# A change to a kernel

A Trainium2 kernel in raw Bass. Each change is traced through the code before it is run; then its result is given, and at the end why.

## The inputs

The reference program's inputs, by name, type and shape:

~~~text
x: float32 [4, 512, 512]
fside_BxS2xS2_0: float32 [4, 512, 512]
ctx_1024: float32 [4, 512, 256]
L0_attn_w_qa: float32 [512, 384]
L0_attn_q_norm_w: float32 [384]
L0_attn_w_qb: float32 [384, 3072]
L0_attn_w_kva: float32 [512, 192]
L0_attn_kv_norm_w: float32 [128]
L0_attn_w_kvb: float32 [128, 4096]
L0_attn_w_o: float32 [2048, 512]
L0_ffn_router_w: float32 [8, 512]
L0_ffn_w1: float32 [8, 512, 128]
L0_ffn_w2: float32 [8, 128, 512]
L0_ffn_w3: float32 [8, 512, 128]
~~~

## The kernel

This version passes the check below. Parts that the changes do not touch are left out, as marked.

~~~python
import concourse.bass as bass
from concourse import mybir
from contextlib import ExitStack
import math
B, L, D = 4, 512, 512
P = 128
TB = L // P
NT = B * TB
DC = D // P
H, DN, DR, DV = 16, 128, 64, 128
QL, KVL = 384, 128
QC = QL // P
# ... lines 13 to 20 left out
def decoder_layer(nc, x, fside, ctxw, w_qa, q_norm_w, w_qb, w_kva, kv_norm_w, w_kvb, w_o,
# ... lines 22 to 30 left out
    x1_dram = nc.dram_tensor("x_after_attention", (B, L, D), fp32, kind="Internal").ap()
    with es:
# ... lines 33 to 37 left out
        banks = [es.enter_context(nc.psum_tensor(f"bank{i}", [P, 512], fp32)) for i in range(8)]
# ... lines 39 to 61 left out
        WA = take(2 * DC * AW, fp16)
        WQ = take(2 * QC * H * DN, fp16)
        WR = take(2 * QC * H * DR, fp16)
# ... lines 65 to 116 left out
        SA = take(DC * AW)
# ... lines 118 to 152 left out
        bankb = [b_[:, :].bitcast(bf16) for b_ in banks]
# ... lines 154 to 170 left out
        def kr(par, kind, tok, n):
            return at(arena16, place_of(par) + (CT_N + CN_N + kind * L + tok), n)
# ... lines 173 to 182 left out
        def qr(par, kind, tok, n):
            return QR[:, (par * 3 + kind) * L + tok:(par * 3 + kind) * L + tok + n]
# ... lines 185 to 196 left out
        def walk(pair):
            for i in range(NPAIR):
                n = i // 2 + TB
                pair(i, i & 1, first=(i == 0), last=(i == NPAIR - 1),
                     prep=(n, (n >> 2) & 1, n & 3) if n < NT else None,
                     ahead=n + 1 if i & 1 and n + 1 < NT else None)
# ... lines 203 to 205 left out
        WF = [take(TB * D) for _ in range(2)]
# ... lines 207 to 212 left out
        WC = [take(TB * INNER) for _ in range(2)]
# ... lines 214 to 218 left out
        QXT = [take(DC * L, bf16) for _ in range(2)]
        QWT = [take(DC * L, bf16) for _ in range(2)]
        assert place[0] <= XA_AT
        place[0] = XA_AT + TB * D
        SG = [take(TB * INNER) for _ in range(2)]
        AG = [take(TB * INNER) for _ in range(2)]
        assert place[0] <= prepared
        place[0] = prepared
        moe = place[0]
        NX.append(take(TB * D))
        HF = [take(TB * D) for _ in range(2)]
        assert place[0] <= XN_AT
        place[0] = XN_AT
        XB += [take(TB * D), XA]
        assert place[0] <= CH_AT
        place[0] = CH_AT
        RWN = take(D)
        RT = take(DC * E)
        AMT = [t[:, 0:32] for t in sm]
        AM = [t[:, 32:40] for t in sm]
        SS, RS = [t[:, 40:44] for t in sm], [t[:, 44:48] for t in sm]
        XM, WM = [t[:, 48:52] for t in sm], [t[:, 52:56] for t in sm]
        IV = [(t[:, 56:60], t[:, 86:90]) for t in sm]
        q6, qmv, qcar = [sm[0][:, 60:84], take(24)], sm[1][:, 60:68], sm[1][:, 68:69]
        pcar = sm[0][:, 84:85]
        qeps, qrs = sm[1][:, 70:74], sm[1][:, 74:78]
        place[0] = moe
        MXT = take(D)
        XT32, XTB = take(D), take(D, bf16)
        MSG = [take(E * FF) for _ in range(2)]
# ... lines 249 to 255 stand in the diff
        (wf_in, wc_in, w1_in, w3_in, w2_in, rw_in, w_cast) = (
            sem(n) for n in ("wf_in", "wc_in", "w1_in", "w3_in", "w2_in", "rw_in", "w_cast"))
        x_in = [sem(f"x_in{b}") for b in range(B - 1)]
        late_const = sem("late_const")
        q_stat, q_agg, q_var, q_rstd, q_norm = (sem(n) for n in ("q_stat", "q_agg", "q_var", "q_rstd", "q_norm"))
        c_t, c_max, c_own, c_pow, c_inv, c_bc = (sem(n) for n in ("c_t", "c_max", "c_own", "c_pow", "c_inv", "c_bc"))
        x_q, x_t, x_te, w_q, w_t, w_te = (sem(n) for n in ("x_q", "x_t", "x_te", "w_q", "w_t", "w_te"))
        qx_r, qw_r, v_bc, l_mm, l_out = (sem(n) for n in ("qx_r", "qw_r", "v_bc", "l_mm", "l_out"))
        w_row, x_own, w_own = (sem(n) for n in ("w_row", "x_own", "w_own"))
        act_s, act_m, wsb_made, x2_made = sem("act_s"), sem("act_m"), sem("wsb_made"), sem("x2_made")
        rt_t, rt_made = sem("rt_t"), sem("rt_made")
        m_stat, m_agg, m_var, m_rstd, m_norm, m_t, m_t32, m_tb = (
            sem(n) for n in ("m_stat", "m_agg", "m_var", "m_rstd", "m_norm", "m_t", "m_t32", "m_tb"))
        m_sc, m_own, m_dz, m_ez, m_w = (sem(n) for n in ("m_sc", "m_own", "m_dz", "m_ez", "m_w"))
        m_x, m_silu, m_h, m_ht, m_hte, m_y, m_out, y_out = (
            sem(n) for n in ("m_x", "m_silu", "m_h", "m_ht", "m_hte", "m_y", "m_out", "y_out"))
        LIN = ((D, 0), (INNER, 1))
        def batch_of(r, u):
            return r * 2 + u
        def layer_of(r, l, u):
            return r * 4 + (l * 2 + u)
        HALVES = [(r, l, u) for r in range(B // 2) for l in range(2) for u in range(2)]
        def preceding(h):
            k = HALVES.index(h)
            return HALVES[k - 1] if k > 0 else None
        def succeeding(h):
            r, l, u = h
# ... lines 283 to 288 stand in the diff
            return QX[u] if kind == 0 else (WF[u] if l == 0 else WC[u]).bitcast(bf16)[:, 0:TB * D]
        def load_weights(sp, u, l, b, after=None):
            w, s, done = ((fside, WF, wf_in), (ctxw, WC, wc_in))[l]
            if after is not None:
                sp.wait_ge(w_t, after * TB + TB)
                sp.wait_ge(done, 32)
            sp.dma_start(s[u].rearrange("p (t n) -> p t n", t=TB),
                         w[b].rearrange("(t p) n -> p t n", p=P)).then_inc(done, 16)
        def load_rows(sp, b):
            sp.wait_ge(xa_out, 16 * (b + 1))
            sp.dma_start(XB[b].rearrange("p (t n) -> p t n", t=TB),
                         x1_dram[b].rearrange("(t p) n -> p t n", p=P)).then_inc(x_in[b], 16)
        def first_loads(sp):
            for k in range(4):
                sp.wait_ge(pt_in[k], 32 * NPAIR)
            sp.wait_ge(qn_mm, 2 * NPAIR)
            sp.wait_ge(r_mm, NPAIR)
            sp.wait_ge(cn_made, NT)
            load_rows(sp, 0)
            for u in range(2):
                load_weights(sp, u, 0, batch_of(0, u))
            load_rows(sp, 1)
            load_rows(sp, 2)
        def later_sync(sp):
            sp.wait_ge(y_mm, NPAIR)
            for u in range(2):
                load_weights(sp, u, 1, batch_of(0, u))
            for c in range(DC):
                sp.dma_start(W1S.rearrange("p (c e f) -> p c e f", c=DC, e=E)[:, c],
                             w1[:, c * P:(c + 1) * P, :].rearrange("e p f -> p e f")).then_inc(w1_in, 16)
            sp.dma_start(RWN[0:E, :], router_w).then_inc(rw_in, 16)
            for c in range(DC):
                sp.dma_start(W3S.rearrange("p (c e f) -> p c e f", c=DC, e=E)[:, c],
# ... lines 322 to 333 left out
            def store(n):
                sp.wait_ge(m_out, n + 1)
                sp.dma_start(out.rearrange("b l n -> (b l) n")[n * P:(n + 1) * P, :], xall(n)).then_inc(y_out, 16)
            for n in range(0, NT):
# ... lines 338 to 340 left out
            store(NT - 2)
            store(NT - 1)
            sp.wait_ge(y_out, 16 * NT)
        def later_pool(pool):
# ... lines 345 to 350 left out
                pool.tensor_tensor(qrs, qeps, half, ALU.pow).then_inc(q_rstd, 1)
                root(r, 0, u)
            def gate_product(r, u):
                for t in range(TB):
                    pool.wait_ge(act_s, (r * 2 + u) * TB + t + 1)
                    pool.tensor_tensor(AG[u][:, t * INNER:(t + 1) * INNER],
                                       SG[u][:, t * INNER:(t + 1) * INNER],
                                       HF[u][:, t * D + INNER:(t + 1) * D], ALU.mult).then_inc(act_m, 1)
            def residual(r, u):
                pool.wait_ge(l_out, layer_of(r, 1, u) * TB + TB)
                pool.tensor_tensor(pcar, half[:, 0:1], half[:, 0:1], ALU.mult)
                X = XB[batch_of(r, u)]
                pool.tensor_tensor(X, X, HF[u], ALU.add).then_inc(x2_made, 1)
            for u in range(2):
                first_root(0, u)
            for r, l, u in HALVES:
                if l == 0:
                    gate_product(r, u)
                    root(r, 1, u)
                else:
                    if r + 1 < B // 2:
                        first_root(r + 1, u)
                    if r + 1 < B // 2 or u == 0:
                        residual(r, u)
            pool.wait_ge(x2_made, B)
            for e in range(E):
                last = pool.memset(IOTA[:, e:e + 1], float(e))
# ... lines 378 to 384 stand in the diff
            rstd_of(0)
            second(0)
            rstd_of(1)
            rstd_of(2)
            second(1)
            for n in range(1, NT - 2):
                rstd_of(n + 2)
                second(n + 1)
            second(NT - 1)
        def later_act(act):
            act.preload_act_table_set("silu_and_others")
            def cast(dst, src, loaded):
                act.wait_ge(loaded, DC * 16)
                act.activation(dst, src, ACT.Copy).then_inc(w_cast, 1)
            def rows_of(l, u, kind):
                return (NX[u] if l == 0 else AG[u]) if kind == 0 else HF[u]
            def rounded(r, l, u, kind):
                wid, li = LIN[l][0], layer_of(r, l, u)
                made, own = ((x_q, x_own), (w_q, w_own))[kind]
                stride = wid if kind == 0 else D
                rows, iv = rows_of(l, u, kind), IV[u][kind]
                act.wait_ge(own, li * 4 + 4)
                for t in range(TB):
                    w = rows[:, t * stride:t * stride + wid]
                    act.activation(w, w, ACT.Copy, bias=ROUND, scale=iv[:, t:t + 1]).then_inc(made, 1)
            def whole(r, l, u, kind):
                wid, li = LIN[l][0], layer_of(r, l, u)
                made, done = ((x_q, qx_r), (w_q, qw_r))[kind]
                stride = wid if kind == 0 else D
                rows = rows_of(l, u, kind)
                for t in range(TB):
                    act.wait_ge(made, li * TB + t + 1)
                    act.activation(rounded_rows(l, u, kind)[:, t * D:t * D + wid], rows[:, t * stride:t * stride + wid],
                                   ACT.Copy, bias=-ROUND).then_inc(done, 1)
            def transposed(r, l, u, kind):
                wid, li = LIN[l][0], layer_of(r, l, u)
                c = wid // P
                tr, te, dst = ((x_t, x_te, QXT), (w_t, w_te, QWT))[kind]
# ... lines 423 to 429 stand in the diff
                act.activation(WSB[u], banks[4 * u + 2][:, :], ACT.Copy).then_inc(wsb_made, 1)
            def silu(r, u):
                for t in range(TB):
                    act.wait_ge(l_out, layer_of(r, 0, u) * TB + t + 1)
                    act.activation(SG[u][:, t * INNER:(t + 1) * INNER], HF[u][:, t * D:t * D + INNER], ACT.Silu)\
                        .then_inc(act_s, 1)
            for h in HALVES:
                r, l, u = h
                prev = preceding(h)
                rounded(r, l, u, 0)
                whole(r, l, u, 0)
                rounded(r, l, u, 1)
                if prev is not None and prev[1] == 0:
                    silu(prev[0], prev[2])
                transposed(r, l, u, 0)
                whole(r, l, u, 1)
                output_scales(r, l, u)
                transposed(r, l, u, 1)
                if h == (0, 1, 0):
                    cast(W1B, W1S, w1_in)
                if h == (0, 1, 1):
# ... lines 451 to 456 stand in the diff
                act.activation(XT32, banks[0][:, :], ACT.Copy).then_inc(m_t32, 1)
            def silus(n):
                act.wait_ge(m_x, 2 * n + 1)
                if n >= 2:
                    act.wait_ge(m_h, n - 1)
# ... lines 462 to 473 stand in the diff
                k = [0]
                def link(ins):
                    k[0] += 1
                    assert k[0] <= per
                    ins.then_inc(sem_, 1)
                    dve.wait_ge(sem_, turn * per + k[0])
                return link
            def norm_stats(r, u, part):
                s = r * 2 + u
                if s < B - 1:
                    dve.wait_ge(x_in[s], 16)
                else:
                    dve.wait_ge(y_added, NPAIR)
                for t in range(part * TB // 2, (part + 1) * TB // 2):
                    last = dve.bn_stats(q6[u][:, 6 * t:6 * t + 6], xall(batch_of(r, u) * TB + t))
                last.then_inc(q_stat, 1)
            def norm_batch(r, u):
                s = r * 2 + u
                dve.wait_ge(q_stat, 2 * s + 2)
                dve.memset(qcar, 0.0)
                for t in range(TB):
                    last = dve.bn_aggr(qmv[:, 2 * t:2 * t + 2], q6[u][:, 6 * t:6 * t + 6])
                last.then_inc(q_agg, 1)
# ... lines 497 to 502 stand in the diff
                                      qmv[:, 2 * t:2 * t + 1], qrs[:, t:t + 1], ALU.subtract, ALU.mult)\
                        .then_inc(q_norm, 1)
            def scales(r, l, u, beside=None):
                wid, li = LIN[l][0], layer_of(r, l, u)
                c = wid // P
# ... lines 508 to 513 stand in the diff
                                      AX.X, ALU.max, apply_absolute_value=True).then_inc(c_bc, 1)
                dve.wait_ge(c_bc, li * 2 * TB + 2 * TB)
                for k in range(2):
                    last = dve.tensor_reduce(am[:, 4 * k:4 * k + c],
                                             AMT[u][:, 16 * k:16 * k + 16].rearrange("p (t c) -> p c t", c=4)[:, 0:c],
                                             AX.X, ALU.max)
                link(last)
                link(dve.tensor_scalar(am, am, 1e-6, None, ALU.max))
                link(dve.reciprocal(am[:, 4:4 + c], am[:, 4:4 + c]))
                dve.tensor_tensor(am[:, 0:c], am[:, 0:c], am[:, 4:4 + c], ALU.mult).then_inc(c_max, 1)
                if beside is not None:
                    norm_stats(*beside, 0)
                dve.wait_ge(c_pow, li + 1)
                link(dve.tensor_scalar(SS[u][:, 0:c], SS[u][:, 0:c], 1e-6, None, ALU.max))
                dve.reciprocal(RS[u][:, 0:c], SS[u][:, 0:c]).then_inc(c_inv, 1)
                if beside is not None:
                    norm_stats(*beside, 1)
            def quantise(r, l, u, kind):
                wid, li = LIN[l][0], layer_of(r, l, u)
                own_ = (x_own, w_own)[kind]
                vlink = chain(own_, li, 4)
                src = (NX[u] if l == 0 else AG[u]) if kind == 0 else (WF[u] if l == 0 else WC[u])
                dst, sc = ((src, XM[u]), (HF[u], WM[u]))[kind]
                m3 = src.rearrange("p (t n) -> p t n", t=TB)
                d3 = dst.rearrange("p (t n) -> p t n", t=TB)
                iv = IV[u][kind]
                dve.wait_ge(v_bc, li * 2 + 1 + kind)
                if l == 0 and kind == 1 and r > 0:
                    dve.wait_ge(x2_made, r * 2 - 1 + u)
                for t in range(TB):
                    last = dve.tensor_tensor(d3[:, t, 0:wid], m3[:, t, :], banks[4 * u + 2 + kind][:, 0:wid], ALU.mult)
                vlink(last)
                vlink(dve.tensor_reduce(sc, d3[:, :, 0:wid], AX.X, ALU.max, apply_absolute_value=True))
                vlink(dve.tensor_scalar(sc, sc, 1e-6, 1.0 / QMAX, ALU.max, ALU.mult))
                dve.reciprocal(iv, sc).then_inc(own_, 1)
            def outputs(r, l, u):
                li = layer_of(r, l, u)
                dve.wait_ge(wsb_made, li + 1)
                dve.wait_ge(qw_r, li * TB + TB)
                for t in range(TB):
                    dve.wait_ge(l_mm, li * TB + t + 1)
                    dve.scalar_tensor_tensor(out=HF[u][:, t * D:(t + 1) * D], in0=out_bank(u, t)[:, :],
                                             scalar=XM[u][:, t:t + 1], in1=WSB[u], op0=ALU.mult,
                                             op1=ALU.mult).then_inc(l_out, 1)
                if l == 1 and u == 1 and r + 1 == B // 2:
# ... lines 559 to 565 stand in the diff
                if prev is not None:
                    quantise(r, l, u, 0)
                quantise(r, l, u, 1)
                if prev is None:
                    scales(0, 0, 1)
                else:
                    outputs(*prev)
                    after = succeeding(prev)
                    if after is not None:
                        if after[1] == 0:
                            norm_batch(after[0], after[2])
                        scales(*after, beside=(1, after[2]) if after[0:2] == (0, 1) else None)
            outputs(*HALVES[-1])
            dve.wait_ge(x2_made, B)
            def stats(n):
# ... lines 581 to 597 stand in the diff
                link(dve.tensor_copy(SCO, banks[1][:, 0:E]))
                dve.memset(mcar2, 0.0)
                link(dve.max(MX, SCO))
                dve.tensor_tensor(DZ, MX[:, 1:2], MX[:, 0:1], ALU.subtract).then_inc(m_dz, 1)
                link(dve.max_index(IX, MX, SCO))
                link(dve.tensor_copy(IXF, IX))
                dve.wait_ge(m_ez, n + 1)
                link(dve.tensor_scalar(DEN, EZ, 1.0, None, ALU.add))
                link(dve.reciprocal(P1, DEN))
                link(dve.tensor_tensor(P2, P1, EZ, ALU.mult))
                dve.tensor_scalar(WV, IOTA, IXF[:, 0:1], P1, ALU.is_equal, ALU.mult)
                dve.tensor_scalar(WV2, IOTA, IXF[:, 1:2], P2, ALU.is_equal, ALU.mult).then_inc(m_w, 1)
                dve.wait_ge(m_w, 2 * n + 1)
                dve.tensor_tensor(WV, WV, WV2, ALU.add).then_inc(m_w, 1)
            def gate(n):
                dve.wait_ge(m_silu, n + 1)
                dve.wait_ge(m_x, 2 * n + 2)
                dve.wait_ge(m_w, 2 * n + 2)
                if not (n == 0):
                    dve.wait_ge(m_ht, 16 * n)
                for e in range(E):
                    o = (e % 4) * FF
                    last = dve.scalar_tensor_tensor(out=MH[:, e * FF:(e + 1) * FF],
                                                    in0=banks[4 + e // 4][:, o:o + FF], scalar=WV[:, e:e + 1],
                                                    in1=MSG[n % 2][:, e * FF:(e + 1) * FF], op0=ALU.mult, op1=ALU.mult)
                last.then_inc(m_h, 1)
            def add_out(n):
                dve.wait_ge(m_y, n + 1)
                dve.tensor_tensor(xall(n), banks[7][:, :], xall(n), ALU.add).then_inc(m_out, 1)
            dve.wait_ge(late_const, 1)
            dve.wait_ge(rt_t, 1)
            dve.tensor_copy(RT, banks[7][:, 0:DC * E]).then_inc(rt_made, 1)
            norm(0)
            route(0)
            norm(1)
            gate(0)
            norm(2)
            route(1)
            for n in range(1, NT - 2):
# ... lines 637 to 643 stand in the diff
            route(NT - 1)
            gate(NT - 1)
            add_out(NT - 2)
            add_out(NT - 1)
        def later_pe(pe, tail):
            def channels(r, l, u, kind):
                wid, li = LIN[l][0], layer_of(r, l, u)
                src = (NX[u] if l == 0 else AG[u]) if kind == 0 else (WF[u] if l == 0 else WC[u])
                if kind == 1:
                    pe.wait_ge(wf_in if l == 0 else wc_in, 32 * r + 32)
                for t in range(TB):
                    if kind == 1 and li >= 2:
                        pe.wait_ge(l_out, (li - 2) * TB + (1, 2, 4, 3)[t])
                    if kind == 0:
                        pe.wait_ge(q_norm if l == 0 else act_m, (r * 2 + u) * TB + t + 1)
                        pe.wait_ge(c_bc, li * 2 * TB + t + 1)
                    for q in range(wid // P):
                        last = pe.transpose(banks[4 * u + t][:, q * P:(q + 1) * P],
                                            src[:, t * wid + q * P:t * wid + (q + 1) * P], identf[:, :])
                    last.then_inc(c_t, 1)
            def spread(r, l, u):
                wid, li = LIN[l][0], layer_of(r, l, u)
                pe.wait_ge(c_inv, li + 1)
                for k, v in ((0, RS[u]), (1, SS[u])):
                    for q in range(wid // P):
                        last = pe.matmul(banks[4 * u + 2 + k][:, q * P:(q + 1) * P], v[:, q:q + 1].to_broadcast([P, P]),
                                         identf[:, :], start=True, stop=True)
# ... lines 671 to 685 stand in the diff
                li = layer_of(r, l, u)
                pe.wait_ge(w_own, li * 4 + 4)
                for q in range(TB):
                    last = pe.matmul(banks[4 * u + 2][:, q * P:(q + 1) * P], WM[u][:, q:q + 1].to_broadcast([P, P]),
                                     identf[:, :], start=True, stop=True)
                last.then_inc(w_row, 1)
            def layer(r, l, u):
                c, li = LIN[l][0] // P, layer_of(r, l, u)
                pe.wait_ge(w_te, li * TB + TB)
                for t in range(TB):
                    if t == 3:
                        pe.wait_ge(wsb_made, li + 1)
                    for q in range(c):
                        last = pe.matmul(out_bank(u, t)[:, :], QXT[u][:, q * L + t * P:q * L + (t + 1) * P],
                                         QWT[u][:, q * L:(q + 1) * L], start=(q == 0), stop=(q == c - 1))
                    last.then_inc(l_mm, 1)
            tail(channels, spread)
            for h in HALVES:
                prev = preceding(h)
                if prev is None:
                    after = (0, 0, 1)
                else:
                    layer(*prev)
                    after = succeeding(prev)
                if after is not None:
                    channels(*after, 1)
                quantised_t(*h, 0)
                if after is not None:
                    channels(*after, 0)
                row_scale(*h)
                quantised_t(*h, 1)
                if after is not None:
                    spread(*after)
            layer(*HALVES[-1])
            pe.wait_ge(rw_in, 16)
            pe.wait_ge(x2_made, B)
            for q in range(DC):
                last = pe.transpose(banks[7][:, q * E:(q + 1) * E], RWN[0:E, q * P:(q + 1) * P], identf[0:E, 0:E])
            last.then_inc(rt_t, 1)
            pe.wait_ge(rt_made, 1)
            pe.wait_ge(w_cast, 3)
            def front(n):
                pe.wait_ge(m_norm, n + 1)
                if not (n == 0):
                    pe.wait_ge(m_t32, n)
                for q in range(DC):
                    last = pe.transpose(banks[0][:, q * P:(q + 1) * P], MXT[:, q * P:(q + 1) * P], identf[:, :])
                last.then_inc(m_t, 1)
            def router(n):
# ... lines 735 to 737 left out
                for q in range(DC):
                    last = pe.matmul(banks[1][:, 0:E], XT32[:, q * P:(q + 1) * P], RT[:, q * E:(q + 1) * E],
                                     start=(q == 0), stop=(q == DC - 1))
                last.then_inc(m_sc, 1)
            def up(n):
                pe.wait_ge(m_tb, n + 1)
                for w, bank, freed in ((W1B, 2, m_silu), (W3B, 4, m_h)):
                    if n > 0:
                        pe.wait_ge(freed, n)
                    for k in range(2):
                        for q in range(DC):
                            o = q * E * FF + k * 512
                            last = pe.matmul(banks[bank + k][:, :], XTB[:, q * P:(q + 1) * P], w[:, o:o + 512],
                                             start=(q == 0), stop=(q == DC - 1))
# ... lines 752 to 765 left out
            for n in range(1, NT - 1):
# ... lines 767 to 770 left out
            up(NT - 1)
            down(NT - 2)
            down(NT - 1)
        block = es.enter_context(nc.Block())
        @block.sync
        def _(sp):
# ... lines 777 to 780 left out
            sp.dma_start(SA.rearrange("p (c n) -> p c n", c=DC)[:, :, 0:QL],
                         w_qa.rearrange("(c p) n -> p c n", p=P)).then_inc(wa_in, 16)
            sp.dma_start(SA.rearrange("p (c n) -> p c n", c=DC)[:, :, QL:AW],
# ... lines 784 to 801 left out
            def store_xa(b):
                sp.wait_ge(y_added, 8 * b + 8)
                dst = x1_dram[b] if isinstance(b, int) else x1_dram[bass.ds(b, 1)].rearrange("a l n -> (a l) n")
                sp.dma_start(dst.rearrange("(t p) n -> p t n", p=P),
# ... lines 806 to 816 left out
            for i in range(NPAIR):
                for g in range(8):
                    turn_probs(i, g)
                    if g == 3 and i % 2 == 0 and i // 2 + 5 < NT:
# ... lines 821 to 830 left out
        def _(pool):
# ... lines 832 to 850 left out
            def bias(G, g):
                pool.wait_ge(s_max, G + 1)
                k = g & 3
                pool.tensor_tensor(NB[:, k:k + 1], NEGM[:, k:k + 1], sc_exp, ALU.mult).then_inc(s_bias, 1)
            def rope_sin(i):
                pool.wait_ge(r_swap, i + 1)
                pool.tensor_tensor(RSW, RSW, SINT, ALU.mult).then_inc(r_sin, 1)
# ... lines 858 to 861 left out
            def rope_split(i, par):
                pool.wait_ge(r_own, i + 1)
                pool.tensor_tensor(QR[:, (par * 3 + 2) * L:(par * 3 + 3) * L], RT1, RHI, ALU.subtract).then_inc(r_split, 1)
            def pair(i, j, first=False, last=False, prep=None, ahead=None):
                G = 8 * i
                for g in range(8):
                    bias(G + g, g)
# ... lines 869 to 891 left out
            def split_out(h, hp):
                pool.wait_ge(ho_hi, h + 1)
                o, w = hp * 1024, HOF[:, hp * D:(hp + 1) * D]
                pool.tensor_scalar(w, at(SO, h * D, D), ainv[:, 4:5], None, ALU.mult).then_inc(ho_own, 1)
                pool.wait_ge(ho_own, h + 1)
                pool.tensor_tensor(HO[:, o + D:o + 2 * D], w, HO[:, o:o + D], ALU.subtract).then_inc(ho_lo, 1)
# ... lines 898 to 924 left out
        def _(act):
            act.preload_act_table_set("exp_and_others")
            def split_rope(k):
                src = SB.rearrange("p (c h n) -> p c h n", c=QC, h=H)[:, :, 8 * k:8 * k + 8, DN:DN + DR]
                dst = WR[:, 0:QC * H * DR].rearrange("p (c h n) -> p c h n", c=QC, h=H)[:, :, 8 * k:8 * k + 8, :]
                for c in range(QC):
                    last = act.activation(dst[:, c], src[:, c], ACT.Copy, scale=ainv[:, 3:4])
                last.then_inc(wr_hi, 1)
            def split_head(h, hp):
# ... lines 934 to 936 left out
                act.activation(HBT[:, hp * 768:hp * 768 + 384], banks[0][:, 0:384], ACT.Copy, scale=ainv[:, 3:4])
                for kv in range(2):
                    last = act.activation(HKT[:, hp * 512 + kv * 256:hp * 512 + kv * 256 + P],
                                          banks[1][:, kv * P:(kv + 1) * P], ACT.Copy, scale=ainv[:, 1 + kv:2 + kv])
                last.then_inc(hw_hi, 1)
            def split_out(h, hp):
                if not (h < 2):
                    act.wait_ge(hw_o, h - 1)
                act.activation(HO[:, hp * 1024:hp * 1024 + D], at(SO, h * D, D), ACT.Copy,
                               scale=ainv[:, 4:5]).then_inc(ho_hi, 1)
# ... lines 947 to 967 left out
            def prep_scale(n):
# ... lines 969 to 971 left out
                act.activation(CF[:, 0:QL], banks[P_BANK][:, 0:QL], ACT.Copy, scale=srq[:, 0:1])
                act.activation(CF[:, QL:QL + KVL], banks[Y_BANK][:, 0:KVL], ACT.Copy,
                               scale=srq[:, 1:2]).then_inc(cf_made, 1)
# ... lines 975 to 978 left out
            def exps(G, g):
# ... lines 980 to 984 left out
                act.activation(pf(k), banks[S_BANKS[G % 3]][:, 0:n], ACT.Exp, bias=NB[:, k:k + 1], scale=sc_exp,
# ... lines 986 to 1011 left out
            def pair(i, j, first=False, last=False, prep=None, ahead=None):
                G = 8 * i
# ... lines 1014 to 1058 left out
            def norm_weights(c):
# ... lines 1060 to 1062 left out
                act.activation(w, w, ACT.Copy, scale=qnw[:, c:c + 1]).then_inc(normed, 1)
            prep_hi(0)
            act.wait_ge(units, 1)
            act.activation(WA[:, 0:DC * AW], SA, ACT.Copy, scale=ainv[:, 0:1]).then_inc(wa_hi, 1)
# ... lines 1067 to 1117 left out
        def _(dve):
# ... lines 1119 to 1123 left out
            def units_of_latents():
# ... lines 1125 to 1129 left out
                own(dve.tensor_scalar(sc_kr, ainv[:, 1:2], amx[:, 0:1], None, ALU.mult))
                own(dve.tensor_scalar(ua2[:, 0:1], amx[:, 0:1], amx[:, 0:1], 1.0 / QL, ALU.mult, ALU.mult))
                dve.tensor_scalar(ua2[:, 1:2], amx[:, 0:1], amx[:, 0:1], 1.0 / KVL, ALU.mult, ALU.mult)\
# ... lines 1133 to 1135 left out
                dve.scalar_tensor_tensor(out=WA[:, DC * AW:2 * DC * AW], in0=SA, scalar=ainv[:, 0:1],
                                         in1=WA[:, 0:DC * AW], op0=ALU.mult, op1=ALU.subtract).then_inc(wa_lo, 1)
            def units_of_heads():
# ... lines 1139 to 1141 left out
                own(dve.tensor_scalar(sc_exp, uk, amx[:, 3:4], 1.0 / math.sqrt(DN + DR), ALU.mult, ALU.mult))
                dve.tensor_scalar(sc_y, amx[:, 2:3], amx[:, 4:5], 1.0 / PSCALE, ALU.mult, ALU.mult).then_inc(units, 1)
            def split_rope(k):
# ... lines 1145 to 1148 left out
                for c in range(QC):
                    last = dve.scalar_tensor_tensor(out=lo[:, c], in0=src[:, c], scalar=ainv[:, 3:4], in1=hi[:, c],
                                                    op0=ALU.mult, op1=ALU.subtract)
                last.then_inc(wr_lo, 1)
            def split_head(h, hp):
                dve.wait_ge(hw_hi, h + 1)
                o = hp * 768
                dve.scalar_tensor_tensor(out=HBT[:, o + 384:o + 768], in0=banks[0][:, 0:384], scalar=ainv[:, 3:4],
                                         in1=HBT[:, o:o + 384], op0=ALU.mult, op1=ALU.subtract)
                for kv in range(2):
                    o = hp * 512 + kv * 256
                    last = dve.scalar_tensor_tensor(out=HKT[:, o + P:o + 2 * P], in0=banks[1][:, kv * P:(kv + 1) * P],
                                                    scalar=ainv[:, 1 + kv:2 + kv], in1=HKT[:, o:o + P],
                                                    op0=ALU.mult, op1=ALU.subtract)
                last.then_inc(hw_lo, 1)
            def head_products(h, hp):
# ... lines 1165 to 1167 left out
                dve.tensor_tensor(q3l[:, :, h * DN:(h + 1) * DN], banks[2][:, 0:384].rearrange("p (c n) -> p c n", c=QC),
                                  q3[:, :, h * DN:(h + 1) * DN], ALU.subtract).then_inc(hw_ql, 1)
                dve.wait_ge(hw_oh, h + 1)
                dve.tensor_tensor(wo(1, h), banks[3][:, :], wo(0, h), ALU.subtract).then_inc(hw_ol, 1)
# ... lines 1172 to 1184 left out
            def prep_xn(n):
                dve.wait_ge(ln_rstd, n + 1)
                src = XA[:, n * D:(n + 1) * D] if n < TB else XT
                dve.tensor_scalar(XN, src, mv[:, 0:1], rstd, ALU.subtract, ALU.mult).then_inc(xn_made, 1)
            def prep_lo(n):
                dve.wait_ge(xn_hi, n + 1)
                dve.tensor_tensor(XH[:, D:2 * D], XN, XH[:, 0:D], ALU.subtract).then_inc(xn_lo, 1)
            def prep_var(n):
                dve.wait_ge(sq_done, n + 1)
                dve.tensor_scalar(sv[:, 0:1], ssq[:, 0:1], ua2[:, 0:1], 1e-6, ALU.mult, ALU.add)
                dve.tensor_scalar(sv[:, 1:2], ssq[:, 1:2], ua2[:, 1:2], 1e-6, ALU.mult, ALU.add).then_inc(sv_made, 1)
            def prep_srq(n):
                dve.wait_ge(srq_pow, n + 1)
                dve.tensor_scalar(srq, srq, amx[:, 0:1], None, ALU.mult).then_inc(srq_made, 1)
            def prep_rope(n, tile):
# ... lines 1200 to 1206 left out
                dve.tensor_tensor(KF[:, 0:DR], ps[:, KVL:KVL + DR], cos, ALU.mult)
                dve.tensor_tensor(KF[:, DR:DR + 32], ps[:, KVL + 32:KVL + 64], sin0, ALU.mult)
                dve.tensor_tensor(KF[:, DR + 32:DR + 64], ps[:, KVL:KVL + 32], sin1, ALU.mult).then_inc(kr_own, 1)
            def prep_rope_sum(n):
# ... lines 1211 to 1213 left out
                dve.tensor_scalar(KF[:, DR:2 * DR], KF[:, 0:DR], sc_kr, None, ALU.mult).then_inc(kr_own, 1)
# ... lines 1215 to 1219 left out
                dve.tensor_tensor(KN[:, DR:P], KF[:, DR:2 * DR], KN[:, 0:DR], ALU.subtract).then_inc(kr_made, 1)
            def prep_split(n):
# ... lines 1222 to 1227 left out
                dve.tensor_tensor(CH[:, 512:1024], CF, CH[:, 0:512], ALU.subtract).then_inc(ch_lo, 1)
# ... lines 1229 to 1240 left out
            def row_scale(G, g):
# ... lines 1242 to 1245 left out
                dve.tensor_scalar(R4[:, k:k + 1], RC[:, k:k + 1], PSCALE, None, ALU.mult).then_inc(s_r4, 1)
            def probs_hi(i, g):
# ... lines 1248 to 1251 left out
                dve.tensor_scalar(ph_part(k, 0), pf(k).rearrange("p (t c) -> p t c", c=P), R4[:, k:k + 1], None,
                                  ALU.mult).then_inc(s_hi, 1)
            def probs_lo(G, g):
                k = g & 3
                dve.wait_ge(s_hi, G + 1)
                dve.scalar_tensor_tensor(out=ph_part(k, 1), in0=pf(k).rearrange("p (t c) -> p t c", c=P),
                                         scalar=R4[:, k:k + 1], in1=ph_part(k, 0), op0=ALU.mult,
                                         op1=ALU.subtract).then_inc(s_lo, 1)
            def out_lo(Hd):
                gpar, slot = (Hd >> 3) & 1, Hd & 7
                dve.wait_ge(o_hi, Hd + 1)
                dve.tensor_tensor(ot(gpar, 1, slot, 0, L), banks[O_BANK][:, :], ot(gpar, 0, slot, 0, L),
                                  ALU.subtract).then_inc(o_lo, 1)
            def qn_lo_(Hd, h):
                dve.wait_ge(qn_hi, Hd + 1)
                dve.tensor_tensor(qn(h, 1, 0, L), banks[Q_BANK][:, :], qn(h, 0, 0, L), ALU.subtract).then_inc(qn_lo, 1)
            def rotate(i):
# ... lines 1269 to 1272 left out
                dve.tensor_tensor(RT1, banks[R_BANK][:, :], COST, ALU.mult).then_inc(r_rot, 1)
            def add_y(q):
# ... lines 1275 to 1277 left out
                dve.scalar_tensor_tensor(out=xa, in0=banks[Y_BANK][:, :], scalar=sc_y, in1=xa, op0=ALU.mult,
                                         op1=ALU.add).then_inc(y_added, 1)
            def pair(i, j, first=False, last=False, prep=None, ahead=None):
                G = 8 * i
# ... lines 1282 to 1385 left out
            def largest(dst, src):
                return dve.tensor_reduce(dst, src, AX.X, ALU.max, apply_absolute_value=True)
# ... lines 1388 to 1394 left out
            own(dve.tensor_scalar(SK, SK, knw, None, ALU.mult))
# ... lines 1396 to 1437 left out
                    prep_lo(2 + h // 4)
                if h in (1, 8):
                    prep_ln(3 + h // 8)
                    prep_xn(3 + h // 8)
                if h in (1, 10):
                    split_rope(h // 10)
                if h in (3, 7):
                    prep_var(n)
                    prep_rope(n, n)
                if h in (4, 8):
                    prep_srq(n)
                    prep_rope_sum(n)
                if h in (5, 9):
                    prep_split(n)
                if h == 6:
                    prep_out(2, 0, 2, Q_BANK)
                if h == 10:
                    prep_out(3, 0, 3, Q_BANK)
                    prep_lo(TB)
                if h == 13:
                    qn_lo_(0, 0)
                if h == 14:
                    rotate(0)
            walk(pair)
            row_scale(8 * NPAIR - 1, 7)
            probs_hi(NPAIR - 1, 7)
# ... lines 1464 to 1480 stand in the diff
            later_dve(dve, tail)
        @block.tensor
        def _(pe):
            pe.wait_ge(const_made, 12)
            def transpose_head(h):
                if h == 0:
                    pe.wait_ge(normed, QC)
                    pe.wait_ge(amax_done, 1)
                else:
                    pe.wait_ge(hw_lo, h)
                for c in range(QC):
                    o = c * H * (DN + DR) + h * (DN + DR)
                    pe.transpose(banks[0][:, c * P:(c + 1) * P], SB[:, o:o + DN], identf[:, :])
                for kv in range(2):
                    last = pe.transpose(banks[1][:, kv * P:(kv + 1) * P], at(SK, h * 256 + kv * P, P), identf[:, :])
                last.then_inc(hw_t, 1)
            def multiply_head(h, hp):
                pe.wait_ge(hw_lo, h + 1)
                if h > 0:
                    pe.wait_ge(hw_ql, h)
                bt, kt = HBT[:, hp * 768:(hp + 1) * 768], HKT[:, hp * 512:(hp + 1) * 512]
                for r in range(QC):
                    for n, (a, b) in enumerate(TRI):
                        last = pe.matmul(banks[2][:, r * P:(r + 1) * P], bt[:, (a * QC + r) * P:(a * QC + r + 1) * P],
                                         kt[:, b * P:(b + 1) * P], start=(n == 0), stop=(n == 2))
                last.then_inc(hw_q, 1)
                pe.wait_ge(ho_lo, h + 1)
# ... lines 1508 to 1518 left out
            def prep_mm(n):
                pe.wait_ge(xn_te, n + 1)
                for lo, wid, bank, done in ((0, QL, P_BANK, qa_mm), (QL, KVL + DR, Y_BANK, kv_mm)):
                    k = 0
                    for c in range(DC):
                        for a, b in TRI:
                            w = (b * DC + c) * AW + lo
                            last = pe.matmul(banks[bank][:, 0:wid], XNT[:, (a * DC + c) * P:(a * DC + c + 1) * P],
                                             WA[:, w:w + wid], start=(k == 0), stop=(k == 3 * DC - 1))
                            k += 1
                    last.then_inc(done, 1)
# ... lines 1530 to 1712 left out
            def tail(channels, spread):
                project(NPAIR - 4, range(GH))
                pe.wait_ge(s_exp, 8 * NPAIR)
                channels(0, 0, 0, 1)
                channels(0, 0, 0, 0)
                project(NPAIR - 3, range(GH))
                project(NPAIR - 2, range(GH))
                spread(0, 0, 0)
                project(NPAIR - 1, range(GH))
                pe.wait_ge(y_added, NPAIR)
            later_pe(pe, tail)
def rope_table():
# ... lines 1725 to 1731 left out
    scale = 0.1 * math.log(factor) + 1.0
    c, s = np.cos(ang) * scale, np.sin(ang) * scale
# ... lines 1734 to 1739 left out
def kernel(**inputs):
# ... lines 1741 to 1746 left out
    for name in _INS + ['rope_table']:
        a = rope_table() if name == 'rope_table' else _np.ascontiguousarray(inputs[name])
        arrays[f"in_{name}"] = a
        args.append(nc.dram_tensor(f"in_{name}", a.shape, _mybir.dt.from_np(a.dtype), kind="ExternalInput").ap())
    args.append(nc.dram_tensor("out_0", (B, L, D), _mybir.dt.float32, kind="ExternalOutput").ap())
# ... lines 1752 to 1754 left out
~~~

## The check

Each version is built for the chip and then run in the instruction-level simulator with its race detector on. The run must end, and the outputs must be finite and agree with the reference within bounds. A version can fail by a data race, a semaphore race, a deadlock, NaN or inf, wrong values, a read of memory that it has not written, or a refusal by the build. The simulator fills memory that was never written with NaN and refuses most reads of bytes that still belong to an earlier tile.

## Change 1, to the kernel above

~~~diff
--- before.py
+++ after.py
@@ -249,7 +249,8 @@
         MH = take(E * FF, bf16)
         MHT = [take(E * FF, bf16) for _ in range(2)]
         ms = take(100)
-        m6, mmv, mcar, meps, mrs = ms[:, 0:6], ms[:, 6:8], ms[:, 8:9], ms[:, 9:10], ms[:, 10:11]
+        m6, mmv, mcar, meps, mrs, mnr = (
+            ms[:, 0:6], ms[:, 6:8], ms[:, 8:9], ms[:, 9:10], ms[:, 10:11], ms[:, 11:12])
         SCO, MX, IXF, IOTA, WV, WV2 = (ms[:, 16 + 8 * k:24 + 8 * k] for k in range(6))
         IX = ms[:, 64:72].bitcast(u32)
         DZ, EZ, DEN, P1, P2, mcar2 = (ms[:, 72 + k:73 + k] for k in range(6))
@@ -283,6 +284,8 @@
             return (r, 1, u) if l == 0 else ((r + 1, 0, u) if r + 1 < B // 2 else None)
         def out_bank(u, t):
             return banks[4 * u + (0, 1, 3, 2)[t]]
+        def turned(u, t, wid):
+            return bankb[4 * u + t % 2][:, t // 2 * D:t // 2 * D + wid]
         def xall(n):
             return at(XB[n // TB], n % TB * D, D)
         def rounded_rows(l, u, kind):
@@ -378,7 +381,11 @@
             last.then_inc(late_const, 1)
             def rstd_of(n):
                 pool.wait_ge(m_var, n + 1)
+                if n > 0:
+                    pool.wait_ge(m_norm, n)
                 pool.tensor_tensor(mrs, meps, half[:, 0:1], ALU.pow).then_inc(m_rstd, 1)
+                pool.wait_ge(m_rstd, 2 * n + 1)
+                pool.tensor_scalar(mnr, mmv[:, 0:1], mrs, -1.0, ALU.mult, ALU.mult).then_inc(m_rstd, 1)
             def second(n):
                 pool.wait_ge(m_dz, n + 1)
                 pool.tensor_tensor(EZ, eone, DZ, ALU.pow).then_inc(m_ez, 1)
@@ -423,7 +430,7 @@
                 for t in range(TB):
                     act.wait_ge(tr, li * TB + t + 1)
                     act.activation(dst[u].rearrange("p (c q) -> p c q", c=DC)[:, 0:c, t * P:(t + 1) * P],
-                                   bankb[4 * u + t % 2][:, 0:wid].rearrange("p (c q) -> p c q", c=c),
+                                   turned(u, t, wid).rearrange("p (c q) -> p c q", c=c),
                                    ACT.Copy).then_inc(te, 1)
             def output_scales(r, l, u):
                 act.wait_ge(w_row, layer_of(r, l, u) + 1)
@@ -451,6 +458,11 @@
                     cast(W3B, W3S, w3_in)
             act.wait_ge(w2_in, 16)
             act.activation(W2B, W1S, ACT.Copy).then_inc(w_cast, 1)
+            def apply(n):
+                act.wait_ge(m_rstd, 2 * n + 2)
+                if n > 0:
+                    act.wait_ge(m_t, n)
+                act.activation(MXT, xall(n), ACT.Identity, bias=mnr, scale=mrs).then_inc(m_norm, 1)
             def front(n):
                 act.wait_ge(m_t, n + 1)
                 act.activation(XTB, banks[0][:, :], ACT.Copy).then_inc(m_tb, 1)
@@ -462,12 +474,17 @@
                 for k in range(2):
                     last = act.activation(MSG[n % 2][:, k * 512:(k + 1) * 512], banks[2 + k][:, :], ACT.Silu)
                 last.then_inc(m_silu, 1)
+            apply(0)
             front(0)
+            apply(1)
             silus(0)
             front(1)
+            apply(2)
             for n in range(1, NT - 1):
                 silus(n)
                 front(n + 1)
+                if n + 2 < NT:
+                    apply(n + 2)
             silus(NT - 1)
         def later_dve(dve, tail):
             def chain(sem_, turn, per):
@@ -497,6 +514,8 @@
                 dve.wait_ge(q_agg, s + 1)
                 dve.tensor_scalar(qeps, qmv.rearrange("p (t a) -> p t a", a=2)[:, :, 1], 1e-5, None, ALU.add)\
                     .then_inc(q_var, 1)
+            def norm_rows(r, u):
+                s = r * 2 + u
                 dve.wait_ge(q_rstd, s + 1)
                 for t in range(TB):
                     dve.tensor_scalar(NX[u][:, t * D:(t + 1) * D], xall(batch_of(r, u) * TB + t),
@@ -508,6 +527,8 @@
                 link = chain(c_own, li, 4)
                 am = AM[u]
                 for t in range(2 * TB):
+                    if t == TB and l == 0 and r > 0:
+                        norm_rows(r, u)
                     a = (TB + t if t < TB else t - TB) * 4
                     dve.wait_ge(c_t, li * 2 * TB + t + 1)
                     dve.tensor_reduce(AMT[u][:, a:a + c], banks[4 * u + t % 4][:, 0:wid].rearrange("p (c q) -> p c q", c=c),
@@ -559,7 +580,7 @@
                     dve.wait_ge(l_out, li * TB + TB)
                     X = XB[batch_of(r, u)]
                     dve.tensor_tensor(X, X, HF[u], ALU.add).then_inc(x2_made, 1)
-            tail(norm_stats, norm_batch, scales, quantise)
+            tail(norm_stats, norm_batch, norm_rows, scales, quantise)
             for h in HALVES:
                 r, l, u = h
                 prev = preceding(h)
@@ -581,17 +602,13 @@
                 dve.bn_stats(m6, xall(n)).then_inc(m_stat, 1)
                 dve.wait_ge(m_stat, n + 1)
                 dve.memset(mcar, 0.0)
+                if n > 0:
+                    dve.wait_ge(m_rstd, 2 * n)
                 dve.bn_aggr(mmv, m6).then_inc(m_agg, 1)
                 dve.wait_ge(m_agg, n + 1)
                 dve.tensor_scalar(meps, mmv[:, 1:2], 1e-5, None, ALU.add).then_inc(m_var, 1)
-            def apply(n):
-                dve.wait_ge(m_rstd, n + 1)
-                if not (n == 0):
-                    dve.wait_ge(m_t, n)
-                dve.tensor_scalar(MXT, xall(n), mmv[:, 0:1], mrs, ALU.subtract, ALU.mult).then_inc(m_norm, 1)
             def norm(n):
                 stats(n)
-                apply(n)
             def route(n):
                 link = chain(m_own, n, 7)
                 dve.wait_ge(m_sc, n + 1)
@@ -637,7 +654,6 @@
                 gate(n)
                 stats(n + 2)
                 add_out(n - 1)
-                apply(n + 2)
                 route(n + 1)
             gate(NT - 2)
             add_out(NT - 3)
@@ -671,15 +687,13 @@
                     last.then_inc(v_bc, 1)
             def quantised_t(r, l, u, kind):
                 wid, li = LIN[l][0], layer_of(r, l, u)
-                made, done, te = ((qx_r, x_t, x_te), (qw_r, w_t, w_te))[kind]
+                made, done = ((qx_r, x_t), (qw_r, w_t))[kind]
                 for t in range(TB):
                     pe.wait_ge(made, li * TB + t + 1)
-                    if t >= 2:
-                        pe.wait_ge(te, li * TB + t - 1)
-                    elif kind == 1:
-                        pe.wait_ge(x_te, li * TB + TB)
+                    if kind == 1:
+                        pe.wait_ge(x_te, li * TB + t + 1)
                     for q in range(wid // P):
-                        last = pe.transpose(bankb[4 * u + t % 2][:, q * P:(q + 1) * P],
+                        last = pe.transpose(turned(u, t, wid)[:, q * P:(q + 1) * P],
                                             rounded_rows(l, u, kind)[:, t * D + q * P:t * D + (q + 1) * P], identb[:, :])
                     last.then_inc(done, 1)
             def row_scale(r, l, u):
@@ -1464,17 +1478,19 @@
             probs_lo(8 * NPAIR - 1, 7)
             out_lo(2 * NPAIR - 2)
             out_lo(2 * NPAIR - 1)
-            def tail(norm_stats, norm_batch, scales, quantise):
+            def tail(norm_stats, norm_batch, norm_rows, scales, quantise):
                 add_y(NPAIR - 5)
                 norm_stats(0, 0, 0)
                 norm_stats(0, 0, 1)
                 norm_batch(0, 0)
+                norm_rows(0, 0)
                 add_y(NPAIR - 4)
                 scales(0, 0, 0)
                 add_y(NPAIR - 3)
                 norm_stats(0, 1, 0)
                 norm_stats(0, 1, 1)
                 norm_batch(0, 1)
+                norm_rows(0, 1)
                 add_y(NPAIR - 2)
                 quantise(0, 0, 0, 0)
                 add_y(NPAIR - 1)
~~~

### Trace

1. The hunks in order.
- a. New column `mnr` = `ms[:, 11:12]`.
- b. New `turned(u, t, wid)`: bank `4u + t%2`, bf16 columns from `t//2*D`.
- c. Pool `rstd_of`: new wait on `m_norm`, new write of `mnr`, two increments of `m_rstd` per tile.
- d. ScalarE `transposed` reads `turned`.
- e. New ScalarE `apply`: writes `MXT`, reads `xall(n)`, `mnr`, `mrs`, increments `m_norm`.
- f. ScalarE order: `apply` calls placed among `front` and `silus`.
- g. `norm_batch` split; `norm_rows` writes `NX[u]` and increments `q_norm`.
- h. `scales` calls `norm_rows` at `t == TB` when `l == 0 and r > 0`.
- i. `tail` gets `norm_rows` as an argument.
- j. `stats` waits `m_rstd >= 2n`; the VectorE `apply` is removed.
- k. The `apply(n + 2)` call leaves the VectorE loop.
- l. TensorE `quantised_t`: the waits on `te` are removed, `x_te` is waited per tile, output goes to `turned`.
- m. `tail` calls `norm_rows(0, 0)` and `norm_rows(0, 1)`.

2. Shapes in b, d, l. A bank is `[P, 512]` fp32, so `bankb` has 1024 bf16 columns. With `D = 512`: t=0 gives bank 4u columns 0 to 511, t=1 bank 4u+1 columns 0 to 511, t=2 bank 4u columns 512 to 1023, t=3 bank 4u+1 columns 512 to 1023. All are in bounds, with even starts. Tiles 0 and 2 share one bank on all 128 partitions, as do tiles 1 and 3.

3. Waits removed in l. Gone are `pe.wait_ge(te, li * TB + t - 1)` for t >= 2 and `pe.wait_ge(x_te, li * TB + TB)` for kind 1 at t < 2. The first made the transposes of tile t wait for the ScalarE copy of tile t-2 out of the same bank. Does anything else order them?

4. Kind 0, h = (0,0,0), li = 0, u = 0. TensorE waits only `pe.wait_ge(made, li * TB + t + 1)`, that is `qx_r` >= 1, 2, 3, 4. ScalarE issues `whole(r, l, u, 0)` (four increments of `qx_r`), then `rounded(r, l, u, 1)`, then `transposed(r, l, u, 0)`. In `transposed`, t=0 waits `x_t >= 1` and reads bank 0 columns 0 to 511. TensorE t=2 waits `qx_r >= 3` and writes bank 0 columns 512 to 1023. That write follows an activation that precedes the copy; the copy follows only the t=0 transposes. Neither waits for the other. In practice `rounded(r, l, u, 1)` with its wait on `w_own` may delay the copy until TensorE has finished, but that is timing and no semaphore states it.

5. Kind 1, same half. ScalarE runs `transposed(.., 0)`, `whole(.., 1)`, `output_scales`, `transposed(.., 1)`. TensorE t=0 waits `qw_r >= 1` and `x_te >= 1` and overwrites bank 0 columns 0 to 511. `x_te >= 1` covers the copy of those same bytes; the copy of tile 2 from the other half of bank 0 is issued on ScalarE before the activation that raises `qw_r`, on a strict FIFO queue. Then t=2 waits `qw_r >= 3` and `x_te >= 3` and writes bank 0 columns 512 to 1023, while the kind 1 copy of tile 0 waits only `w_t >= 1` and reads columns 0 to 511. TensorE no longer waits on `w_te` inside `quantised_t`; the next such wait is `pe.wait_ge(w_te, li * TB + TB)` in `layer`, after all four tiles. The pair is unordered, and so is tile 3 against the copy of tile 1 in bank 1. The same holds for li = 3 (banks 4, 5; `qw_r >= 15` against `w_t >= 13`) and li = 7 (`qw_r >= 31` against `w_t >= 29`).

6. Do disjoint columns make it safe? The Trainium skill, page "PSUM — Partial Sum Buffer", states that two engines on one bank and quadrant at the same time collide whether they touch the same bytes or disjoint columns, and that guarding must go by bank and quadrant, not by address. The writes and reads here span all four quadrants. This is a PSUM bank conflict between a TensorE write and a ScalarE read, missing from the semaphore order on every schedule.

7. Hunks g, h, m: `NX` and `q_norm`. For r = 0, `norm_rows` follows `norm_batch` directly, so the instruction stream is unchanged. For r = 1, `scales(1, 0, u)` first reduces t = 0..3, which need `c_t` from `channels(*after, 1)`; that call waits on `wf_in` and `l_out`, not on `q_norm`. At t = 4 `norm_rows` waits `q_rstd >= s + 1` (3 or 4) and raises `q_norm` to 12 or 16, which `channels(*after, 0)` needs together with `c_bc >= li*8 + t + 1`, met by the first four reduces. No cycle forms. `qmv` and `qrs` are shared between u, but `norm_rows(1, 0)` is issued within `scales(1, 0, 0)`, before `norm_batch(1, 1)`, and the later `c_t` waits of that `scales` call, which lie behind `q_norm` on TensorE, cover its reads of `qmv`. `scales(0, 0, u)` skips the call through `r > 0`, so `q_norm` counts 16 in all.

8. Hunks a, c, e, j: `mnr`, `mrs`, `mmv`, `meps`. Column 11 lies between `mrs` (10) and `SCO` (16), free. n=0: Pool waits `m_var >= 1`, writes `mrs` (`m_rstd` = 1), waits 1, writes `mnr` (= 2); `apply(0)` waits 2. So `mnr` is written before its first read. n=5: Pool waits `m_var >= 6` and `m_norm >= 5`, so `apply(4)` has read `mrs` and `mnr`; values go to 11 and 12; `apply(5)` waits 12. n=15: 31, 32. `stats(n)` waits `m_rstd >= 2n` before `bn_aggr` overwrites `mmv`, which covers the Pool read for n-1; `meps` is written later still. Each semaphore has one incrementing engine. The value is `x*rstd - mean*rstd`, the earlier formula. All operands are fp32 in SBUF, and the ScalarE page says identity is in every table set.

9. `MXT` and `xall(n)`. `apply(n)` waits `m_t >= n`, the transposes that read `MXT`; TensorE `front(n)` waits `m_norm >= n + 1`. `add_out(n)` overwrites `xall(n)` after `m_y >= n + 1`, which lies behind `front(n)` on TensorE and so behind `apply(n)`. `MXT` aliases the region at `moe`; its first write follows `stats(0)`, behind `dve.wait_ge(x2_made, B)`, through `m_var` and `m_rstd`.

10. Hunks f, k: order. ScalarE calls `apply` for 0, 1, 2 and then n+2 up to 15, sixteen in all. `apply(n+2)` needs `rstd_of(n+2)`, which needs `stats(n+2)` (issued after `gate(n)`, needing `silus(n)`, earlier on ScalarE) and `apply(n+1)`. On Pool `rstd_of(n+2)` precedes `second(n+1)`; `route(n+1)` needs only `front(n+1)`, issued before `apply(n+2)`. At the start, `rstd_of(2)` needs `stats(2)`, behind `gate(0)` and `silus(0)`; `front(1)` needs `apply(1)` only. The TensorE order of `front`, `router`, `up` and `down` is left out; the printed lines show no cycle.

11. Weighing. Steps 7 to 10 close on printed waits. Steps 4 to 6 leave one fault: transposes of tiles 2 and 3 write banks that ScalarE reads for tiles 0 and 1 with no order between them, first at h = (0,0,0) in bank 0, before the expert stage starts. The bytes are disjoint, so a check by address alone would let it through with right values. The forecast is a data race in the form of a PSUM bank conflict.

Verdict before the run: it fails with a data race (chance of passing: 14 in 100).

### Result

The version failed with a data race.

~~~text
PsumBankConflict: PSUM bank conflict (core 0): Activation READ(bank0) and the earlier PE WRITE(bank0) both use PSUM bank 0, partitions 0-31, and nothing orders them: the earlier instruction is PE instruction #4972 and engine Activation is only synchronized with PE instructions through #4964.
Prior Instruction I-15853 :  PE Matmult out=[dt.bfloat16@bank0_set+896:[[1024, 128], [1, 128]]] in=[dt.bfloat16@identb_set:[[128, 128], [1, 128]], dt.bfloat16@arena_set+60288:[[104800, 128], [1, 128]]] start_tensor_calc=True stop_tensor_calc=True is_transpose=True tile_size=(128, 128) tile_position=(0, 0)  update:S[x_t]++1
Current Instruction I-3757 : ACT Activation wait:S[x_t]>=1 out=[dt.bfloat16@arena_set+62976:[[104800, 128], [512, 4], [1, 128]]] in=[dt.bfloat16@bank0_set:[[1024, 128], [1, 512]], 0, 1, 0] func=ActivationFunctionType.Copy  update:S[x_te]++1
~~~

## Trying a fix

Step 4 found it: PE #4972 writes `bank0_set+896`, tile 2's fourth block (512 + 384); Activation, released by `x_t` >= 1, knows PE only through #4964, tile 0's last. Both kinds need each copy to follow its bank's second tile, which keeps TensorE free of the removed waits.

~~~diff
--- before.py
+++ after.py
@@ -429,5 +429,5 @@
                 tr, te, dst = ((x_t, x_te, QXT), (w_t, w_te, QWT))[kind]
                 for t in range(TB):
-                    act.wait_ge(tr, li * TB + t + 1)
+                    act.wait_ge(tr, li * TB + min(t + 3, TB))
                     act.activation(dst[u].rearrange("p (c q) -> p c q", c=DC)[:, 0:c, t * P:(t + 1) * P],
                                    turned(u, t, wid).rearrange("p (c q) -> p c q", c=c),
~~~

The waits become 3, 4, 4, 4 per layer, so both tiles of a bank are written before its first copy. TensorE needs only `qx_r`, or `qw_r` and `x_te`, all raised by earlier ScalarE instructions, so no cycle forms. Kind 1 writes follow all kind 0 copies through `qw_r`. The remaining risk is a hidden fault in the expert stage, where lines of `down` are not printed. Chance of passing: 80 in 100.

The patched version passed the check.

The run confirms that waits of 3, 4, 4, 4 satisfy the check for both kinds; it was not run on a chip. The patch cures the fault: no copy can now overlap the second tile written to its bank. It also gives up an overlap that was allowed, that of tile 0's copy with tile 1's transposes in the other bank. "Both kinds need each copy to follow" is too strong: the removed `te` wait would order each pair the other way. The forecast's risk in `down` was a guess at left-out lines; no fault showed there.

## Why change 1 failed

The rule comes from the Trainium skill, page "PSUM — Partial Sum Buffer": two engines on one bank and quadrant need an order even on disjoint columns. Before the change, `pe.wait_ge(te, li * TB + t - 1)` gave that order.

By that page a chip raises `PSUM_COLLISION` and can read wrong data if the accesses overlap; whether they overlap here is not run.

The trace in hindsight. Steps 4 and 6 decided it and named the reported pair; as step 4 suspected, the write ran before the copy. The kind 1 pair of step 5 is the same fault, closed in the patched version by the same line. Its appeal to ScalarE FIFO order, through `qw_r`, still stands in the patched version, and the simulator accepts it.

Step 10 has two false claims. "`route(n+1)` needs only `front(n+1)`": it also waits `m_ez` from `second(n+1)`, which follows `rstd_of(n+2)` on Pool. "`front(1)` needs `apply(1)` only": TensorE also waits `m_t32 >= 1`.

Steps 9 and 10 rested on the left-out TensorE order, step 7 on left-out Pool lines for `qrs`. Step 11's "Steps 7 to 10 close on printed waits" is therefore false. The patched version keeps the code of steps 7 to 10, which settles them for the simulator.

To carry over. When a change packs several tiles into one PSUM bank and drops the wait between them, list for each bank every TensorE write and every ScalarE or VectorE read or write, and find what orders each pair of accesses by two different engines in one quadrant, ScalarE against VectorE included. Disjoint columns within one bank and quadrant do not replace that order.
